# A change to a kernel

A Trainium2 kernel in Tile for eight cores. Each change is traced through the code before it is run; then its result is given, and at the end why.

## The reference

~~~python
import numpy as np
import jax
import jax.numpy as jnp
def _softmax(x, axis=-1):
    return jax.nn.softmax(x, axis=axis)
def _gelu(x):
    return jax.nn.gelu(x, approximate=True)
def _silu(x):
    return jax.nn.silu(x)
def _sigmoid(x):
    return jax.nn.sigmoid(x)
def _layernorm(x, axis=-1, eps=1e-05):
    m = jnp.mean(x, axis=axis, keepdims=True)
    v = jnp.var(x, axis=axis, keepdims=True)
    return (x - m) / jnp.sqrt(v + eps)
def _scatter_add(tgt, idx, src, axis=0):
    return tgt.at[idx].add(src)
def _segment_sum(src, seg, n):
    return jax.ops.segment_sum(src, seg, n)
kernel_name = 'mk_xattn_ffn_d1_seqx_r2_80f759'
def setup_float32(seed: int=0):
    np.random.seed(seed)
    _w = jnp.asarray
    def _rec_inputs():
        import jax
        import jax.numpy as jnp
        _rk = jax.random.key(0)
        x = -0.000125 + 0.9999 * jax.random.normal(jax.random.fold_in(_rk, 1), (8, 100, 512), jnp.float32)
        _lenS = 100 - jax.random.randint(jax.random.fold_in(_rk, 7), (8,), 0, max(1, 100 // 4) + 1, jnp.int32)
        _lenS2 = 722 - jax.random.randint(jax.random.fold_in(_rk, 8), (8,), 0, max(1, 722 // 4) + 1, jnp.int32)
        _ctx_1024P = jax.random.normal(jax.random.fold_in(_rk, 11), (8, 16, 512), jnp.float32)
        _ctx_1024c = jax.random.dirichlet(jax.random.fold_in(_rk, 511), 0.3 * jnp.ones((16,), jnp.float32), (8, 722))
        _ctx_1024t = jnp.einsum('bsk,bkd->bsd', _ctx_1024c, _ctx_1024P)
        _ctx_1024t = _ctx_1024t * jax.lax.rsqrt(jnp.mean(jnp.square(_ctx_1024t)) + 1e-12) * 0.953939
        ctx_1024 = -1.78809e-06 + 0.0312453 * (_ctx_1024t + 0.3 * jax.random.normal(jax.random.fold_in(_rk, 611), (8, 722, 512), jnp.float32))
        return (x, ctx_1024)
    x, ctx_1024 = _rec_inputs()
    def _L0_xattn_setup():
        import jax, jax.numpy as jnp
        import numpy as np
        E, T, H, F = (16, 1024, 512, 2048)
        key = jax.random.key(0)
        kx, k1, k2, k3 = jax.random.split(key, 4)
        s = 1.0 / np.sqrt(H)
        return {'x': jax.random.normal(kx, (E, T, H), dtype=jnp.float32), 'w1': jax.random.normal(k1, (E, F, H), dtype=jnp.float32) * s, 'v1': jax.random.normal(k2, (E, F, H), dtype=jnp.float32) * s, 'w2': jax.random.normal(k3, (E, F, H), dtype=jnp.float32) * s}
    _L0_xattn_all = _L0_xattn_setup()
    _L0_xattn_in = {k: v for k, v in _L0_xattn_all.items() if k in ()}
    del _L0_xattn_all
    def _L0_ffn_setup():
        import jax, jax.numpy as jnp
        import numpy as np
        B, S, D, F, E = (2, 1024, 512, 1024, 16)
        key = jax.random.key(0)
        k = jax.random.split(key, 4)
        scale1 = float(np.sqrt(2.0 / D))
        scale2 = float(np.sqrt(2.0 / F))
        return {'h': jax.random.normal(k[0], (B, S, D), dtype=jnp.float32), 'router_w': jax.random.normal(k[1], (D, E), dtype=jnp.float32) * (1.0 / np.sqrt(D)), 'w1': jax.random.normal(k[2], (E, D, F), dtype=jnp.float32) * scale1, 'b1': jnp.zeros((E, F), dtype=jnp.float32), 'w2': jax.random.normal(k[3], (E, F, D), dtype=jnp.float32) * scale2, 'b2': jnp.zeros((E, D), dtype=jnp.float32)}
    _L0_ffn_all = _L0_ffn_setup()
    _L0_ffn_in = {k: v for k, v in _L0_ffn_all.items() if k in ('router_w', 'w1', 'b1', 'w2', 'b2')}
    del _L0_ffn_all
    return {'x': x, 'ctx_1024': ctx_1024, 'L0_ffn_router_w': _L0_ffn_in['router_w'], 'L0_ffn_w1': _L0_ffn_in['w1'], 'L0_ffn_b1': _L0_ffn_in['b1'], 'L0_ffn_w2': _L0_ffn_in['w2'], 'L0_ffn_b2': _L0_ffn_in['b2']}
def reference_float32(x, ctx_1024, L0_ffn_router_w, L0_ffn_w1, L0_ffn_b1, L0_ffn_w2, L0_ffn_b2):
    import jax
    import jax.numpy as jnp
    def _L0_xattn_ref(x, w1, v1, w2):
        import jax, jax.numpy as jnp
        import numpy as np
        E, T, H, F = (16, 1024, 512, 2048)
        x1 = jnp.einsum('eth,efh->etf', x, w1)
        x2 = jnp.einsum('eth,efh->etf', x, v1)
        h = jax.nn.gelu(x1, approximate=True) * x2
        return jnp.einsum('etf,efh->eth', h, w2)
    def _L0_ffn_ref(h, router_w, w1, b1, w2, b2):
        import jax, jax.numpy as jnp
        import numpy as np
        B, S, D, F, E = (2, 1024, 512, 1024, 16)
        b, s, d = h.shape
        x = h.reshape(-1, d)
        logits = x @ router_w
        assign = jnp.argmax(logits, axis=-1)
        w = jax.nn.sigmoid(jnp.take_along_axis(logits, assign[:, None], axis=1)[:, 0])
        hh = jnp.einsum('nd,edf->nef', x, w1) + b1
        hh = jax.nn.gelu(hh, approximate=False)
        all_out = jnp.einsum('nef,efd->ned', hh, w2) + b2
        out = jnp.take_along_axis(all_out, assign[:, None, None], axis=1)[:, 0, :]
        out = out * w[:, None]
        return out.reshape(b, s, d)
    x = x + _L0_xattn_ref(_layernorm(x, axis=-1), ctx_1024, ctx_1024, ctx_1024)
    x = x + _L0_ffn_ref(_layernorm(x, axis=-1), L0_ffn_router_w, L0_ffn_w1, L0_ffn_b1, L0_ffn_w2, L0_ffn_b2)
    return x
_drawn_inputs = setup_float32
def setup_float32(seed=0):
    import zlib
    import numpy as np
    out = dict(_drawn_inputs(seed))
    spreads = {'L0_ffn_b1': (0.0, 0.416), 'L0_ffn_b2': (0.0, 0.407)}
    factors = {}
    for name, (base, spread) in spreads.items():
        noise = np.random.default_rng([zlib.crc32(name.encode()), seed]).standard_normal(out[name].shape)
        drawn = base * np.exp(spread * noise) if base else spread * noise
        out[name] = jnp.asarray(drawn.astype(out[name].dtype))
    for name, factor in factors.items():
        out[name] = (out[name] * factor).astype(out[name].dtype)
    return out
def setup_inputs():
    return {k: jnp.asarray(v).astype(jnp.bfloat16) for k, v in setup_float32(0).items()}
def reference(**inputs):
    out = reference_float32(**{k: v.astype(jnp.float32) for k, v in inputs.items()})
    return jax.tree.map(lambda v: v.astype(jnp.bfloat16), out)
~~~

## The kernel

This version passes the check below.

~~~python
import concourse.bass as bass
from concourse import mybir
from concourse.expressions import smax, smin
from concourse.replica_groups import get_cc_xor_peer_info
BF = mybir.dt.bfloat16
F32 = mybir.dt.float32
U32 = mybir.dt.uint32
I32 = mybir.dt.int32
ACT = mybir.ActivationFunctionType
ALU = mybir.AluOpType
AX = mybir.AxisListType
ET = mybir.EngineType
G = [list(range(8))]
MESH = ("core_a", "core_b", "hbm")
T, D, S, E, F = 100, 512, 722, 16, 1024
NB = 8
CAP = 256
W = CAP - 2
ROUND = 128
MORE = -(-(NB * T - W) // ROUND)
XW = T + E + 1
LW = 128
def input_shard_spec():
    return {
        "x": (MESH, None, None),
        "ctx_1024": (MESH, None, None),
        "L0_ffn_w1": (MESH, None, None),
        "L0_ffn_b1": (MESH, None),
        "L0_ffn_w2": (MESH, None, None),
    }
def kernel(tc, ins, outs):
    nc = tc.nc
    x, ctx = ins["x"], ins["ctx_1024"]
    rw, w1, b1 = ins["L0_ffn_router_w"], ins["L0_ffn_w1"], ins["L0_ffn_b1"]
    w2, b2 = ins["L0_ffn_w2"], ins["L0_ffn_b2"]
    out = outs[0]
    SB = [min(128, S - 128 * j) for j in range(6)]
    PE, AC, DV = ET.PE, ET.Activation, ET.DVE
    with tc.sbuf_pool(name="sb", bufs=1) as pool, tc.psum_pool(name="ps", bufs=1) as psp, \
            tc.manual_schedule(engines={PE, AC, DV, ET.Pool}):
        def sb(shape, dt, name):
            return pool.tile(shape, dt, name=name)
        def ps(shape, dt, name, bank):
            return psp.tile(shape, dt, name=name, tag=f"b{bank}")
        x_sb = sb([T, D], BF, "x_sb")
        nc.sync.dma_start(out=x_sb[:], in_=x[0])
        xw = sb([128, 4, LW], BF, "xw")
        ctx_sb = sb([128, 6, D], BF, "ctx_sb")
        cf = ctx[0]
        nc.vector.memset(xw[:, :, T + E:], 1.0)
        h = sb([128, 6, LW], BF, "h")
        nc.scalar.dma_start(out=ctx_sb[:, 0:2, :], in_=cf[0:256].rearrange("(q p) d -> p q d", p=128))
        nc.sync.dma_start(out=ctx_sb[:, 2:4, :], in_=cf[256:512].rearrange("(q p) d -> p q d", p=128))
        nc.scalar.dma_start(out=ctx_sb[:, 4, :], in_=cf[512:640])
        rw_sb = sb([128, 4, E], BF, "rw_sb")
        nc.sync.dma_start(out=rw_sb[:], in_=rw[:, :].rearrange("(k p) e -> p k e", p=128))
        nc.sync.dma_start(out=ctx_sb[0:82, 5, :], in_=cf[640:722])
        w1_sb = sb([128, 2, 4, F], BF, "w1_sb")
        w2_sb = sb([128, 2, 8, D], BF, "w2_sb")
        b1_r = sb([16, 128], BF, "b1_r")
        b1_sb = sb([1, 2, F], BF, "b1_sb")
        b2_sb = sb([128, D], BF, "b2_sb")
        zero = sb([128, 512], BF, "zero")
        nc.vector.memset(zero[:], 0.0)
        ones = sb([128, CAP], BF, "ones")
        nc.vector.memset(ones[:], 1.0)
        ones32 = sb([T, 128], F32, "ones32")
        nc.vector.memset(ones32[:], 1.0)
        mhalf = sb([T, 1], F32, "mhalf")
        nc.vector.memset(mhalf[:], -0.5)
        qinc = sb([128, 2 * NB + 1], F32, "qinc")
        nc.vector.memset(qinc[:, 0:1], 1.0)
        qs = sb([128, NB], F32, "qs")
        nc.vector.memset(qs[:], 0.0)
        ohT = sb([128, LW], BF, "ohT")
        nc.vector.memset(ohT[:], 0.0)
        nc.vector.memset(h[:, :, T:], 0.0)
        nc.vector.memset(b2_sb[:], 0.0)
        ctxT = sb([128, 6, 4, 128], BF, "ctxT")
        nc.vector.memset(ctxT[:, 5, :, SB[5]:], 0.0)
        warm_in = sb([128, 1], F32, "warm_in")
        nc.vector.memset(warm_in[:], 0.0)
        dummy = sb([128, 1], F32, "dummy")
        nc.scalar.activation(out=dummy[:], in_=warm_in[:], func=ACT.Gelu_apprx_tanh)
        ident = sb([128, 128], BF, "ident")
        nc.gpsimd.affine_select(out=ident[:], in_=ones[:, :128], pattern=[[-1, 128]], compare_op=ALU.is_equal,
                                fill=0.0, base=0, channel_multiplier=1)
        tri = sb([T, T], BF, "tri")
        nc.gpsimd.affine_select(out=tri[:], in_=ones[:T, :T], pattern=[[1, T]], compare_op=ALU.is_gt,
                                fill=0.0, base=0, channel_multiplier=-1)
        iota_i = sb([128, CAP], I32, "iota_i")
        xall = [sb([128, NB, 256], BF, f"xall{i}") for i in range(2)]
        for i in range(2):
            nc.sync.dma_start(out=xall[i][96:].rearrange("p (a b) f -> p a (b f)", a=4), in_=zero[96:].unsqueeze(1).to_broadcast([32, 4, 512]))
        for e in range(2):
            for i in range(2):
                nc.sync.dma_start(out=w1_sb[:, e, :, i * 512:(i + 1) * 512],
                                  in_=w1[e, :, i * 512:(i + 1) * 512].rearrange("(k p) f -> p k f", p=128))
        nc.sync.dma_start(out=b2_sb[0:E, :], in_=b2[:, :])
        iota0 = sb([T, E], F32, "iota0")
        iotab = sb([128, CAP], BF, "iotab")
        ovf = sb([128, 4, NB * T], BF, "ovf")
        iotac = sb([T, ROUND], BF, "iotac")
        def pool_setup():
            nc.gpsimd.iota(iota_i[:], pattern=[[1, CAP]], base=0, channel_multiplier=0)
            nc.gpsimd.tensor_copy(iota0[:], iota_i[:T, :E])
            nc.gpsimd.tensor_copy(iotab[:], iota_i[:])
            nc.gpsimd.memset(iotab[:, 0:W + 2:W + 1], -1.0)
            nc.gpsimd.memset(ovf[:, :, 0:5 * T + 1:5 * T], 0.0)
            nc.gpsimd.tensor_scalar(out=iotac[:], in0=iota_i[:T, :ROUND], scalar1=1.0, scalar2=None, op0=ALU.add)
        pool_setup()
        def ln_stats(srcs, name):
            st = sb([T, len(srcs), 6], F32, name + "_st")
            for i, src in enumerate(srcs):
                nc.vector.bn_stats(out=st[:, i], in_=src)
            mv = sb([T, 2], F32, name + "_mv")
            nc.vector.bn_aggr(out=mv[:], in_=st[:].rearrange("p a b -> p (a b)"))
            ve = sb([T, 1], F32, name + "_ve")
            nc.vector.tensor_scalar(out=ve[:], in0=mv[:, 1:2], scalar1=1e-5, scalar2=None, op0=ALU.add)
            rstd = sb([T, 1], F32, name + "_rstd")
            pw = nc.gpsimd.tensor_tensor(out=rstd[:], in0=ve[:], in1=mhalf[:], op=ALU.pow)
            nm = sb([T, 1], F32, name + "_nm")
            nc.vector.tensor_scalar(out=nm[:], in0=mv[:, 0:1], scalar1=-1.0, scalar2=None, op0=ALU.mult)
            return mv, rstd, nm, pw
        def warm(n, bank, cols=256):
            z = ps([128, cols], F32, "z", bank)
            for _ in range(n):
                nc.tensor.matmul(z[:], lhsT=zero[:, :128], rhs=zero[:, :cols], start=True, stop=True)
        warm(10, 7)
        xT_ps = ps([128, 4, T], BF, "xT_ps", 3)
        for k in range(4):
            nc.tensor.transpose(xT_ps[:, k], x_sb[:, k * 128:(k + 1) * 128], ident[:T, :T])
        nc.scalar.copy(xw[:, :, :T], xT_ps[:])
        mv1, rstd1, nm1, pw1 = ln_stats([x_sb[:]], "l1")
        nc.sync.dma_start(out=b1_r[:], in_=b1[:, :].rearrange("e (c p) -> (e c) p", p=128))
        nc.sync.dma_start(out=b1_sb[:], in_=b1[:, :].rearrange("(o e) f -> o e f", o=1))
        dg = sb([T, 2, T], F32, "dg")
        nc.vector.tensor_scalar(out=dg[:, 0], in0=ident[:T, :T], scalar1=nm1[:], scalar2=None, op0=ALU.mult)
        mc = sb([128, 2 * T], F32, "mc")
        csn = sb([T, E], F32, "csn")
        x1_ps = [ps([128, 2, XW], F32, f"x1_ps{p}", (4, 5, 3)[p]) for p in range(2)]
        t32 = sb([128, 6, T], F32, "t32")
        g32 = sb([128, 6, T], F32, "g32")
        c32 = sb([128, 6, E + 1], F32, "c32")
        chl = sb([128, 6, 2, E + 1], BF, "chl")
        def ctx_t(j, copy):
            n = SB[j]
            tp = ps([128, 4, 128], BF, "tp", j % 3)
            for k in range(4):
                nc.tensor.transpose(tp[:, k, :n], ctx_sb[:n, j, k * 128:(k + 1) * 128], ident[:n, :n])
            copy(ctxT[:, j, :, :n], tp[:, :, :n])
        def mm1(j):
            for k in range(4):
                nc.tensor.matmul(x1_ps[j // 2][:, j % 2], lhsT=ctxT[:, j, k], rhs=xw[:, k, :XW], start=(k == 0), stop=(k == 3))
        def act1(p, eng):
            xp, s = x1_ps[p], slice(2 * p, 2 * p + 2)
            for i in range(2):
                nc.vector.scalar_tensor_tensor(out=t32[:, 2 * p + i], in0=mc[:, :T], scalar=xp[:, i, T + E:], in1=xp[:, i, :T],
                                               op0=ALU.mult, op1=ALU.add)
            mrb = mc[:, T:2 * T].unsqueeze(1).to_broadcast([128, 2, T])
            nc.vector.tensor_tensor(out=t32[:, s], in0=t32[:, s], in1=mrb, op=ALU.mult)
            def split():
                nc.scalar.copy(c32[:, s], xp[:, :, T:XW])
                nc.scalar.copy(chl[:, s, 0], xp[:, :, T:XW])
            if p:
                split()
            nc.scalar.activation(out=g32[:, s], in_=t32[:, s], func=ACT.Gelu_apprx_tanh)
            if not p:
                split()
            eng.tensor_tensor(out=h[:, s, :T], in0=t32[:, s], in1=g32[:, s], op=ALU.mult)
        def low(s):
            nc.gpsimd.tensor_tensor(out=chl[:, s, 1], in0=c32[:, s], in1=chl[:, s, 0], op=ALU.subtract)
        def x2_part(*js):
            for j in js:
                n = SB[j]
                nc.tensor.matmul(x2_w[:], lhsT=h[:n, j], rhs=ctx_sb[:n, j], start=False, stop=(j == 5))
        def lg_part(*js):
            for j in js:
                n = SB[j]
                for l in range(2):
                    nc.tensor.matmul(lg_w[:], lhsT=h[:n, j], rhs=chl[:n, j, l], start=False, stop=(j == 5 and l == 1))
        vcopy, scopy = nc.vector.tensor_copy, nc.scalar.copy
        nc.vector.tensor_scalar(out=dg[:, 1], in0=ident[:T, :T], scalar1=rstd1[:], scalar2=None, op0=ALU.mult)
        ctx_t(0, scopy)
        ctx_t(1, vcopy)
        ctx_t(2, scopy)
        nc.vector.tensor_copy(xw[:, :, T:T + E], rw_sb[:])
        mc_ps = ps([128, 2 * T], F32, "mc_ps", 3)
        nc.tensor.matmul(mc_ps[:], lhsT=ones32[:], rhs=dg[:], start=True, stop=True)
        nc.vector.tensor_copy(mc[:], mc_ps[:])
        ctx_t(3, scopy)
        mm1(0)
        mm1(1)
        ctx_t(4, scopy)
        ctx_t(5, scopy)
        mm1(2)
        mm1(3)
        x1_ps.append(ps([128, 2, XW], F32, "x1_ps2", 3))
        mm1(4)
        mm1(5)
        act1(0, nc.gpsimd)
        act1(1, nc.gpsimd)
        low(slice(0, 4))
        cs_ps = ps([LW, E], F32, "cs_ps", 6)
        for k in range(4):
            nc.tensor.matmul(cs_ps[:], lhsT=ones[:, :LW], rhs=xw[:, k, T:T + E], start=(k == 0), stop=(k == 3))
        x2_w = ps([LW, D], F32, "x2_ps", 0)
        x2_ps = x2_w[:T]
        nc.tensor.matmul(x2_w[:], lhsT=ident[:T], rhs=x_sb[:], start=True, stop=False)
        lg_w = ps([LW, E + 1], F32, "lg_ps", 4)
        lg_ps = lg_w[:T]
        for k in range(4):
            nc.tensor.matmul(lg_w[:], lhsT=xw[:, k], rhs=xw[:, k, T:XW], start=(k == 0), stop=False)
        act1(2, nc.vector)
        low(slice(4, 6))
        nc.scalar.activation(out=dummy[:], in_=warm_in[:], func=ACT.Gelu)
        nc.vector.tensor_scalar(out=csn[:], in0=cs_ps[:T], scalar1=-1.0 / D, scalar2=None, op0=ALU.mult)
        x2_part(0, 1, 2, 3)
        lg_part(0, 1, 2, 3, 4, 5)
        x2_part(4, 5)
        warm(6, 6, 512)
        oall = sb([T, NB, 2], BF, "oall")
        with tc.collective(replica_groups=G, shared_outs=[oall[:], xall[0][:T], xall[1][:T]], sems=5, stream="o") as cc:
            nm2 = sb([T, 1], F32, "nm2")
            nc.vector.tensor_scalar(out=nm2[:], in0=lg_ps[:, E:], scalar1=-1.0 / D, scalar2=None, op0=ALU.mult)
            lg = sb([T, E], F32, "lg")
            nc.vector.scalar_tensor_tensor(out=lg[:], in0=csn[:], scalar=lg_ps[:, E:], in1=lg_ps[:, :E], op0=ALU.mult, op1=ALU.add)
            sq = sb([T, D], BF, "sq")
            ss = sb([T, 1], F32, "ss")
            nc.scalar.activation(out=sq[:], in_=x2_ps, func=ACT.Square, bias=nm2[:], accum_out=ss[:])
            mx = sb([T, 8], F32, "mx")
            nc.vector.max(mx[:], lg[:])
            mi = sb([T, 8], U32, "mi")
            nc.vector.max_index(mi[:], mx[:], lg[:])
            mif = sb([T, 1], F32, "mif")
            nc.vector.tensor_copy(mif[:], mi[:, 0:1])
            oh = sb([T, E], BF, "oh")
            nc.vector.tensor_scalar(out=oh[:], in0=iota0[:], scalar1=mif[:], scalar2=None, op0=ALU.is_equal)
            var2 = sb([T, 1], F32, "var2")
            nc.gpsimd.tensor_scalar(out=var2[:], in0=ss[:], scalar1=1.0 / D, scalar2=1e-5, op0=ALU.mult, op1=ALU.add)
            rstd2 = sb([T, 1], F32, "rstd2")
            nc.gpsimd.tensor_tensor(out=rstd2[:], in0=var2[:], in1=mhalf[:], op=ALU.pow)
            xn2 = [sb([T, 128], BF, f"xn2{k}") for k in range(4)]
            shift = sb([T, 1], F32, "shift")
            nc.vector.tensor_scalar(out=xn2[0][:], in0=x2_ps[:, :128], scalar1=nm2[:], scalar2=rstd2[:], op0=ALU.add, op1=ALU.mult)
            nc.vector.tensor_tensor(out=shift[:], in0=nm2[:], in1=rstd2[:], op=ALU.mult)
            b1T = sb([128, 16], F32, "b1T")
            bt_ps = ps([128, 16 + T], BF, "bt_ps", 5)
            nc.tensor.transpose(bt_ps[:, :16], b1_r[:], ident[:16, :16])
            nc.tensor.transpose(bt_ps[:E, 16:], oh[:], ident[:T, :T])
            for k in range(1, 4):
                nc.scalar.activation(out=xn2[k][:], in_=x2_ps[:, k * 128:(k + 1) * 128], func=ACT.Identity, scale=rstd2[:], bias=shift[:])
                if k == 1:
                    nc.scalar.copy(ohT[:E, :T], bt_ps[:E, 16:])
                    nc.scalar.copy(b1T[:], bt_ps[:, :16])
            incs = [cc.remote_dma_broadcast_einops(oall[:], oh[:].rearrange("p (s e) -> p s e", s=8), remote_sem=cc.sems[0],
                                                   rearrange="R p S e -> S p R e")]
            xk = [xall[k // 2][:T, :, (k % 2) * 128:(k % 2 + 1) * 128] for k in range(4)]
            for k in range(4):
                incs.append(cc.remote_dma_broadcast_einops(xk[k], xn2[k][:], remote_sem=cc.sems[1 + k], repeat="R p f -> S p R f"))
            for sem, inc, dst in zip(cc.sems, incs, [oall[:]] + xk):
                cc.wait_inc(sem, inc, acquire=[dst])
        part = [sb([128, NB, T], BF, f"part{i}") for i in range(4)]
        yr = [sb([128, NB, T], BF, f"yr{i}") for i in range(4)]
        fall = [sb([T, NB, 256], BF, f"fall{i}") for i in range(2)]
        fin = [sb([T, 256], BF, f"fin{i}") for i in range(2)]
        with tc.collective(replica_groups=G, shared_outs=[t[:] for t in yr + fall], sems=6, stream="r") as cc:
            z = sb([T, 1], F32, "z")
            nc.vector.tensor_scalar(out=z[:], in0=mx[:, 0:1], scalar1=rstd2[:], scalar2=0.5, op0=ALU.mult, op1=ALU.mult)
            th = sb([T, 1], F32, "th")
            gated = nc.scalar.activation(out=th[:], in_=z[:], func=ACT.Tanh)
            def after_tokens(dma):
                tc.add_manual_dep(dma.ins, gated.ins.name,
                                  mybir.DependencyInfo(mybir.DependencyClass.Sync, mybir.DependencyReason.DATA),
                                  reason="the tokens leave first")
            for i in range(2):
                for e in range(2):
                    after_tokens(nc.sync.dma_start(out=w2_sb[:, e, :, i * 256:(i + 1) * 256],
                                                   in_=w2[e, :, i * 256:(i + 1) * 256].rearrange("(k p) f -> p k f", p=128)))
            gps = [ps([128, 2 * CAP], F32, f"gp{k}", (2, 3, 4, 7)[k]) for k in range(4)]
            def clear(k):
                nc.tensor.matmul(gps[k][:], lhsT=zero[:, :128], rhs=zero[:], start=True, stop=True)
            oflat = oall[:].rearrange("p b e -> p e b")
            pc_ps = ps([128, 2, 2 * NB], F32, "pc_ps", 1)
            nc.tensor.matmul(pc_ps[:, 1], lhsT=ones[:T, :128], rhs=oflat, start=True, stop=True)
            nc.tensor.matmul(pc_ps[:T, 0], lhsT=tri[:], rhs=oflat, start=True, stop=True)
            for k in range(4):
                clear(k)
            bb_ps = ps([LW, D], F32, "bb_ps", 5)
            nc.tensor.matmul(bb_ps[:], lhsT=ohT[:], rhs=b2_sb[:], start=True, stop=True)
            nc.vector.tensor_tensor_scan(out=qinc[:, 1:], data0=ones[:, :2 * NB], data1=pc_ps[:, 1], initial=1.0,
                                         op0=ALU.mult, op1=ALU.add)
            oh3 = [oflat[:, e] for e in range(2)]
            q = sb([T, 2 * NB], F32, "q")
            nc.vector.tensor_tensor(out=q[:], in0=pc_ps[:T, 0], in1=qinc[:T, :2 * NB], op=ALU.add)
            edges = sb([1, 8], F32, "edges")
            nc.vector.tensor_scalar(out=edges[:], in0=qinc[0:1, 2::2], scalar1=W + 1.0, scalar2=None, op0=ALU.min)
            fold = sb([T, 1], F32, "fold")
            nc.vector.tensor_scalar(out=fold[:], in0=qinc[:T, NB:NB + 1], scalar1=float(W), scalar2=None, op0=ALU.add)
            q0 = sb([T, NB], F32, "q0")
            q1 = sb([T, NB], F32, "q1")
            fits = sb([T, NB], F32, "fits")
            nc.vector.scalar_tensor_tensor(out=fits[:], in0=q[:, NB:], scalar=float(W), in1=oh3[1], op0=ALU.is_le, op1=ALU.mult)
            nc.vector.tensor_tensor(out=q0[:], in0=q[:, :NB], in1=oh3[0], op=ALU.mult)
            wi = sb([1, 9], I32, "wi")
            nc.vector.tensor_copy(wi[:, 0:4], edges[:, 0:4])
            nc.vector.scalar_tensor_tensor(out=q1[:], in0=q[:, NB:], scalar=fold[:], in1=fits[:], op0=ALU.subtract, op1=ALU.mult)
            nc.vector.tensor_scalar(out=wi[:, 4:8], in0=edges[:, 4:8], scalar1=edges[:, 3:4], scalar2=1.0, op0=ALU.subtract, op1=ALU.add)
            nc.vector.tensor_scalar(out=wi[:, 8:9], in0=qinc[0:1, 2 * NB:], scalar1=-1.0, scalar2=None, op0=ALU.add)
            nc.vector.tensor_tensor(out=qs[:T], in0=q0[:], in1=q1[:], op=ALU.subtract)
            P = sb([128, NB, CAP], BF, "P")
            LAST = 0
            for b in range(NB - 1, -1, -1):
                if b == LAST:
                    dist = sb([128, CAP], BF, f"dist{b}")
                    nc.scalar.activation(out=dist[:], in_=iotab[:], func=ACT.Abs, scale=-1.0, bias=qs[:, b:b + 1])
                    nc.scalar.activation(out=P[:, b], in_=dist[:], func=ACT.Relu, scale=-1.0, bias=1.0)
                else:
                    nc.vector.tensor_scalar(out=P[:, b], in0=iotab[:], scalar1=qs[:, b:b + 1], scalar2=None, op0=ALU.is_equal)
            ci = sb([1, 1], I32, "ci")
            nc.gpsimd.tensor_scalar(out=ci[:], in0=qinc[0:1, 2 * NB:], scalar1=ROUND / 2 - 1.5 - W, scalar2=1.0 / ROUND,
                                    op0=ALU.add, op1=ALU.mult)
            x2 = sb([T, D], F32, "x2")
            nc.scalar.copy(x2[:], x2_ps)
            def load(t, i, n, engines, hi, lo=0):
                _, got = nc.values_load_multi_w_load_instructions(t[0:1, i:i + n], engines=engines, min_val=lo, max_val=hi,
                                                                  skip_runtime_bounds_check_because="bounded where it is made")
                return got
            def shapes(engine, registers, a, b=()):
                engine.move_shape(registers, [[(1, n)] for n in a] + [[(-1, n)] for n in b])
            def side(t, e):
                return t[:, ::-1] if e else t
            gate = sb([T, 1], F32, "gate")
            nc.vector.tensor_scalar(out=gate[:], in0=th[:], scalar1=0.5, scalar2=0.5, op0=ALU.mult, op1=ALU.add)
            res = sb([T, D], F32, "res")
            nc.vector.scalar_tensor_tensor(out=res[:], in0=bb_ps[:T], scalar=gate[:], in1=x2[:], op0=ALU.mult, op1=ALU.add)
            PT = sb([128, 2, NB, T], BF, "PT")
            def slots_to_tokens(m):
                pt = ps([128, NB, T], BF, "pt", m)
                for b in range(NB):
                    nc.tensor.transpose(pt[:, b], P[:T, b, m * 128:(m + 1) * 128], ident[:T, :T])
                nc.vector.tensor_copy(PT[:, m], pt[:])
            xs = [sb([128, 4, CAP], BF, f"xs{e}") for e in range(2)]
            warm(2, 6, 512)
            sr = [[nc.tensor.shape_register(4 * e + i) for i in range(4)] for e in range(2)]
            so = [nc.tensor.shape_register(8 + i) for i in range(2)]
            asr = [nc.scalar.shape_register(i) for i in range(2)]
            shapes(nc.tensor, so, (1, 1))
            *ends, nAB = load(wi, 0, 9, [PE, AC, DV], NB * T)
            shapes(nc.tensor, sr[0], ends[:4])
            shapes(nc.tensor, sr[1], (), ends[4:])
            shapes(nc.scalar, asr, ends[3:4], ends[7:])
            def gather(k, e, pair):
                for b in (2 * pair, 2 * pair + 1):
                    nc.tensor.matmul(side(gps[k][:, :CAP], e).shape_from_register(sr[e][pair]),
                                     lhsT=xall[k // 2][:, b, (k % 2) * 128:(k % 2 + 1) * 128],
                                     rhs=side(P[:, b], e).shape_from_register(sr[e][pair]), start=(b % 2 == 0), stop=(b % 2 == 1))
            P_o = sb([T, NB, ROUND], BF, "P_o")
            q_o = sb([T, NB], F32, "q_o")
            mask = sb([128, 2], F32, "mask")
            xr_o = sb([128, D], BF, "xr_o")
            x_o = sb([128, 4, ROUND], BF, "x_o")
            hr_o = sb([128, 2, F], BF, "hr_o")
            h_o = sb([128, 16, ROUND], BF, "h_o")
            y_o = sb([128, D], BF, "y_o")
            PT_o = sb([128, NB, T], BF, "PT_o")
            sem_o = tc.alloc_semaphore("further")
            def further(rounds, banks):
                V, M, A = nc.vector, nc.tensor, nc.scalar
                phases = []
                def phase(engine, *steps):
                    phases.append((engine, steps))
                def rows_of_tokens():
                    for i in range(2):
                        for b in range(NB):
                            last = M.matmul(banks[0][:, i * 256:(i + 1) * 256], lhsT=P_o[:, b], rhs=xall[i][:T, b],
                                            start=(b == 0), stop=(b == NB - 1))
                    return last
                def expert_of_slot():
                    for b in range(NB):
                        last = M.matmul(banks[1][:, 0:2], lhsT=P_o[:, b], rhs=oall[:, b], start=(b == 0), stop=(b == NB - 1))
                    return last
                def turned(bank, srcs, n, w):
                    for i, src in enumerate(srcs):
                        last = M.matmul(banks[bank][:, i * w:(i + 1) * w], lhsT=src, rhs=ident[:n, :n], start=True, stop=True)
                    return last
                def up(e, i):
                    M.matmul(banks[2 * e + i][:], lhsT=ones[0:1, :ROUND], rhs=b1_sb[:, e, i * 512:(i + 1) * 512], start=True, stop=False)
                    for k in range(4):
                        last = M.matmul(banks[2 * e + i][:], lhsT=x_o[:, k], rhs=w1_sb[:, e, k, i * 512:(i + 1) * 512],
                                        start=False, stop=(k == 3))
                    return last
                def down():
                    for i in range(16):
                        last = M.matmul(banks[0][:], lhsT=h_o[:, i], rhs=w2_sb[:, i // 8, i % 8], start=(i == 0), stop=(i == 15))
                    return last
                def back(c, g):
                    return M.matmul(banks[2 * (c % 2) + g][:, :4 * T], lhsT=y_o[:, c * 128:(c + 1) * 128],
                                    rhs=PT_o[:, 4 * g:4 * g + 4], start=True, stop=True)
                def add(c, g):
                    o = ovf[:, c, 4 * T * g:4 * T * (g + 1)]
                    return V.tensor_tensor(out=o, in0=o, in1=banks[2 * (c % 2) + g][:, :4 * T], op=ALU.add)
                ei = [(e, i) for e in range(2) for i in range(2)]
                phase(V, *[lambda b=b: V.tensor_scalar(out=P_o[:, b], in0=iotac[:], scalar1=q_o[:, b:b + 1], scalar2=None,
                                                       op0=ALU.is_equal) for b in range(NB)])
                phase(M, rows_of_tokens, expert_of_slot,
                      *[lambda g=g: turned(2 + g, [P_o[:, 4 * g + b] for b in range(4)], T, T) for g in range(2)])
                phase(V, lambda: V.tensor_copy(xr_o[:], banks[0][:]), lambda: V.tensor_copy(mask[:], banks[1][:, 0:2]),
                      *[lambda g=g: V.tensor_copy(PT_o[:, 4 * g:4 * g + 4].rearrange("p b t -> p (b t)"), banks[2 + g][:, :4 * T])
                        for g in range(2)])
                phase(M, lambda: turned(0, [xr_o[:, k * 128:(k + 1) * 128] for k in range(4)], 128, 128))
                phase(V, lambda: V.tensor_copy(x_o[:].rearrange("p k n -> p (k n)"), banks[0][:]))
                phase(M, *[lambda e=e, i=i: up(e, i) for e, i in ei])
                phase(A, *[lambda e=e, i=i: A.activation(out=hr_o[:, e, i * 512:(i + 1) * 512], in_=banks[2 * e + i][:],
                                                         func=ACT.Gelu, scale=mask[:, e:e + 1]) for e, i in ei])
                phase(M, *[lambda e=e, i=i: turned(2 * e + i, [hr_o[:, e, i * 512 + c * 128:i * 512 + (c + 1) * 128] for c in range(4)],
                                                   128, 128) for e, i in ei])
                phase(A, *[lambda e=e, i=i: A.copy(h_o[:, 8 * e + 4 * i:8 * e + 4 * i + 4].rearrange("p c n -> p (c n)"),
                                                   banks[2 * e + i][:]) for e, i in ei])
                phase(M, down)
                phase(A, lambda: A.copy(y_o[:], banks[0][:]))
                for half in range(2):
                    cg = [(2 * half + c, g) for c in range(2) for g in range(2)]
                    phase(M, *[lambda c=c, g=g: back(c, g) for c, g in cg])
                    phase(V, *[lambda c=c, g=g: add(c, g) for c, g in cg])
                phase(V, lambda: V.tensor_scalar(out=q_o[:], in0=q_o[:], scalar1=-float(ROUND), scalar2=None, op0=ALU.add))
                total = sum(len(steps) for _, steps in phases)
                with nc.Fori(0, rounds, engines=[PE, AC, DV]) as i:
                    count = 0
                    for engine, steps in phases:
                        engine.wait_ge(sem_o, i * total + count)
                        for step in steps:
                            step().then_inc(sem_o, 1)
                        count += len(steps)
            with tc.If(nAB > W):
                shapes(nc.tensor, so, (5 * T, 3 * T))
                (rounds,) = load(ci, 0, 1, [PE, AC, DV], MORE, 1)
                nc.vector.memset(ovf[:], 0.0)
                nc.vector.tensor_tensor(out=q0[:], in0=q[:, :NB], in1=oh3[0], op=ALU.mult)
                nc.vector.tensor_tensor(out=q1[:], in0=q[:, NB:], in1=oh3[1], op=ALU.mult)
                nc.vector.scalar_tensor_tensor(out=q_o[:], in0=q0[:], scalar=-float(W), in1=q1[:], op0=ALU.add, op1=ALU.add)
                banks = [ps([128, 2 * CAP], F32, "bank_o", k) for k in (5, 6, 0, 1)]
                with tc.tile_critical(name="further", sync_engine=DV):
                    further(rounds, banks)
            for ks in ((0, 1), (2,), (3,)):
                for pair in range(3, -1, -1):
                    for k in ks:
                        for e in range(2):
                            gather(k, e, pair)
            for k in range(4):
                gp = gps[k]
                nc.scalar.activation(out=xs[0][:, k].shape_from_register(asr[0]), in_=gp[:, :CAP].shape_from_register(asr[0]), func=ACT.Copy)
                nc.vector.tensor_copy(xs[1][:, k], gp[:, :CAP])
            slots_to_tokens(0)
            hT = [sb([128, 8, CAP], BF, f"hT{e}") for e in range(2)]
            order = [(c + 1 - e, e) for c in range(-1, 8) for e in range(2) if 0 <= c + 1 - e < 8]
            for n, (c, e) in enumerate(order):
                if n == 11:
                    slots_to_tokens(1)
                i = n % 6
                hp = gps[i][:, :CAP] if i < 4 else ps([128, CAP], F32, "hp", i + 1)[:]
                for k in range(4):
                    nc.tensor.matmul(side(hp, e).shape_from_register(sr[e][3]), lhsT=w1_sb[:, e, k, c * 128:(c + 1) * 128],
                                     rhs=side(xs[e][:, k], e).shape_from_register(sr[e][3]), start=(k == 0), stop=(k == 3))
                nc.scalar.activation(out=side(hT[e][:, c], e).shape_from_register(asr[e]), in_=side(hp, e).shape_from_register(asr[e]),
                                     func=ACT.Gelu, bias=b1T[:, 8 * e + c:8 * e + c + 1])
            ysb = sb([128, 2, 4, 128], BF, "ysb")
            yT = sb([128, 4, CAP], BF, "yT")
            def stage2(c):
                y = gps[c][:, :CAP]
                for e in range(2):
                    for k in range(8):
                        nc.tensor.matmul(side(y, e).shape_from_register(sr[e][3]), lhsT=w2_sb[:, e, k, c * 128:(c + 1) * 128],
                                         rhs=side(hT[e][:, k], e).shape_from_register(sr[e][3]), start=(k == 0), stop=(k == 7))
                nc.vector.tensor_copy(yT[:, c], y)
            def y_rows(c):
                tp = ps([128, 2, 128], BF, "typ", c % 2)
                for m in range(2):
                    nc.tensor.transpose(tp[:, m], yT[:, c, m * 128:(m + 1) * 128], ident[:])
                scopy(ysb[:, :, c], tp[:])
            def ungather(c):
                for g, (b0, bz) in enumerate(((0, 5), (5, NB))):
                    up = ps([128, bz - b0, T], F32, "up", ((2, 3), (4, 5), (6, 2), (3, 4))[c][g])
                    for m in range(2):
                        nc.tensor.matmul(up[:], lhsT=ysb[:, m, c], rhs=PT[:, m, b0:bz], start=(m == 0), stop=False)
                    o = ovf[:, c, b0 * T:bz * T]
                    nc.tensor.matmul(up[:].rearrange("p b t -> p (b t)").shape_from_register(so[g]), lhsT=ident[:],
                                     rhs=o.shape_from_register(so[g]), start=False, stop=True)
                    (vcopy if g else scopy)(part[c][:, b0:bz], up[:])
            stage2(0)
            stage2(1)
            y_rows(0)
            stage2(2)
            y_rows(1)
            ungather(0)
            stage2(3)
            y_rows(2)
            ungather(1)
            y_rows(3)
            ungather(2)
            ungather(3)
            def to_rank0(H):
                sem = cc.sems[4 + H]
                scopy(fall[H][:, 0], fin[H][:])
                for arm in tc.SwitchCoreId([ET.Pool, ET.SP], n=128):
                    r = arm.logical % 8
                    peers = [get_cc_xor_peer_info(arm.logical - r + q, q, node_id_4=arm.node_id_4) for q in range(8)]
                    if r == 0:
                        cc.wait_inc(sem, sum(bin(p.peer_dma_mask).count("1") for p in peers[1:]), acquire=[fall[H][:]])
                        nc.sync.dma_start(out=out[:, :, H * 256:(H + 1) * 256].rearrange("b t d -> t b d"), in_=fall[H][:])
                    else:
                        p = peers[r]
                        cc.remote_dma(fall[H][:, r], fin[H][:], remote_sem=sem, pid=p.peer_pid,
                                      routing_id=p.peer_routing_id, dma_engine_mask=p.peer_dma_mask)
            for c in range(4):
                inc = cc.remote_dma_broadcast_einops(yr[c][:], part[c][:], remote_sem=cc.sems[c], rearrange="R p S f -> S p R f")
                cc.wait_inc(cc.sems[c], inc, acquire=[yr[c][:]])
            for p, bank in (((0, 1), 7), ((2,), 0), ((3,), 1)):
                sm = ps([T, len(p), 128], F32, "sm", bank)
                for j, c in enumerate(p):
                    for b in range(NB):
                        nc.tensor.matmul(sm[:, j], lhsT=yr[c][:, b], rhs=ident[:], start=(b == 0), stop=(b == NB - 1))
                lo, hi, H = p[0] * 128, (p[-1] + 1) * 128, p[0] // 2
                nc.vector.scalar_tensor_tensor(out=fin[H][:, lo - 256 * H:hi - 256 * H], in0=sm[:].rearrange("t c d -> t (c d)"),
                                               scalar=gate[:], in1=res[:, lo:hi], op0=ALU.mult, op1=ALU.add)
                if p[-1] % 2:
                    to_rank0(H)
~~~

## The check

Each version is built for the chip and then run in the instruction-level simulator with its race detector on. The run must end, and the outputs must be finite and agree with the reference within bounds. A version can fail by a data race, a semaphore race, a deadlock, NaN or inf, wrong values, a read of memory that it has not written, or a refusal by the build. The simulator fills memory that was never written with NaN and refuses most reads of bytes that still belong to an earlier tile. Tile gives a tile its slot at its first write; tiles of one tag take their slots in the order in which the code first writes them, while other ready work may be reordered; a deadlock over slots is found when the kernel is built. The race detector takes semaphore waits and drains, with what follows from them, as order. Queue order serves between TensorE's matmuls and transposes, except in the row-tile case below; on another engine it does not order a compute instruction's write after an earlier compute instruction's read, whatever the distance. It also counts as data races, when nothing orders them, two engines on one PSUM bank and 32-partition quadrant, reads included; two matmuls from different row tiles of one tiling mode into one bank and quadrant; and two Pool instructions in which different Q7 cores both read or both write the same 16 partitions, the cores being counted from each operand's start partition. A wait on an engine's compute instruction covers its earlier compute instructions. Most reads of SBUF or PSUM bytes last written under another tensor's name are refused, padding included.

## Change 1, to the kernel above

~~~diff
--- before.py
+++ after.py
@@ -15,7 +15,7 @@
 T, D, S, E, F = 100, 512, 722, 16, 1024
 NB = 8
 CAP = 256
-W = CAP - 2
+W = 64
 ROUND = 128
 MORE = -(-(NB * T - W) // ROUND)
 XW = T + E + 1
~~~

### Trace

1. The diff has one hunk: `W = CAP - 2` (254) becomes `W = 64`. `CAP` stays 256. Touched uses: `MORE`, the `iotab` memset, `edges`, `fold`, `fits`, `ci`, `tc.If(nAB > W)`, and `q_o`. No tile shape, PSUM tag or semaphore is altered.

2. `MORE = -(-(800 - 64) // 128)` is ceil(5.75) = 6, formerly 5. It is only the upper bound in `load(ci, 0, 1, ..., MORE, 1)`. `ci` is (n + 1 + 62.5 - 64)/128 = (n - 0.5)/128. If the conversion rounds to nearest, n = 65 gives 0.504, so 1; n = 192 gives 1.496, so 1; n = 800 gives 6.25, so 6. Values of n above 64 stay inside [1, 6].

3. `memset(iotab[:, 0:W + 2:W + 1], -1.0)` now hits columns 0 and 65 (0:66:65), formerly 0 and 255. Both are in bounds. Columns 66 to 255 keep their own numbers, so they can now match a `qs` above 65.

4. Do expert-0 tokens past 64 do damage? `q0` is not clipped, so a token at position 70 sets column 70 of `P`. `edges` is clipped at 65, so expert 0's gather covers columns 0 to 64 at most and leaves 70 out. Column 70 of each `gps` bank holds zeros from `clear(k)`, unless the reversed side reaches it. For ordinary counts the term through `PT` is therefore zero, and the further rounds carry the token. This one is harmless there.

5. Where do expert-1 tokens go? The scan starts at 1, so `qinc[NB]` is 1 + n0 and expert 1's `q` runs from n0 + 1. `fold` is 1 + n0 + 64. The first such token has `q1` = n0 + 1 - (n0 + 65) = -64, hence `qs` = 64. The next gets 63, and the last fitting one (`q` = 64) gets n0 + 1. With n0 = 40 and n1 = 50, slots 64 down to 41 are taken by 24 tokens, and `P` has its ones in those columns.

6. Does the reversed side reach these columns? `side(t, e)` is `t[:, ::-1]` over the full 256 columns of `P[:, b]` and `gps[k][:, :CAP]`, so it starts at column 255. Its length is `edges[7] - edges[3] + 1` = 65 - 41 + 1 = 25, covering columns 255 to 231. In the unchanged code slot 254 is the second column from the end, with one dummy at 255, so length and slots agree. Here columns 231 to 255 of `P` are zero in this example, and slots 41 to 64 are outside. Even the longest length, 65, reaches only column 191, never 64.

7. What do those slots receive afterwards? Expert 0 writes columns 0 to 40 only (`ends[3]` = 41). Columns 41 to 64 of the gather stay zero. The `hp` matmuls and `stage2` use the same two ranges, so `y` in 41 to 64 of each `gps[c]` is still the cleared zero. The Trainium skill's PSUM page says `first_mm` clears bits but not data, so unwritten columns keep those zeros. `yT` copies them, finite.

8. Do further rounds rescue these tokens? `q_o` is `q - W`. For the 24 tokens `q` is 41 to 64, so `q_o` is -23 to 0, while `iotac` holds 1 to 128. None match. `rows_of_tokens` therefore never picks them up. Their part stays zero, and `fin` gives only x2 plus gate times b2.

9. Could the routing hide this? It needs every core to have either n0 of at least 64 or no expert-1 token among the first 64. The 800 tokens spread over 16 experts average 50 per expert. Eight cores all escaping is improbable even with uneven routing. Where n is at most 64, every expert-1 token of that core is lost.

10. Does anything earlier stop the run? The `If` body waits on `sem_o` at `i * total + count` before each phase, and every step increments once, so the rounds are ordered from phase to phase. Its `ovf` memset covers all bytes read under `so`. The counts loaded into registers are bounded by 65 or 800. `xs[1]` is copied from fully cleared banks, so no unwritten byte or NaN enters.

11. Weighed: the displacement of expert 1's slots from its reversed window follows on any schedule and yields finite, wrong rows. The more frequently taken overflow branch is a smaller, only possible risk. The forecast is wrong values.

Verdict before the run: it gives wrong values (chance of passing: 4 in 100).

### Result

The version gave wrong values.

~~~text
AssertionError: relative error 1.350186e-01 > 2e-2
assert 0.1350186143555781 < 0.02
~~~

## Trying a fix

Steps 5 to 8 found it: `fold` places expert 1 from slot 64 down, `side` reads from column 255, hence `relative error 1.350186e-01 > 2e-2`. The line `W = 64` set it off. `fold` and the `iotab` marks must follow `CAP`, keeping the limit of 64.

~~~diff
--- before.py
+++ after.py
@@ -106,5 +106,5 @@
             nc.gpsimd.tensor_copy(iota0[:], iota_i[:T, :E])
             nc.gpsimd.tensor_copy(iotab[:], iota_i[:])
-            nc.gpsimd.memset(iotab[:, 0:W + 2:W + 1], -1.0)
+            nc.gpsimd.memset(iotab[:, 0:CAP:CAP - 1], -1.0)
             nc.gpsimd.memset(ovf[:, :, 0:5 * T + 1:5 * T], 0.0)
             nc.gpsimd.tensor_scalar(out=iotac[:], in0=iota_i[:T, :ROUND], scalar1=1.0, scalar2=None, op0=ALU.add)
@@ -297,5 +297,5 @@
             nc.vector.tensor_scalar(out=edges[:], in0=qinc[0:1, 2::2], scalar1=W + 1.0, scalar2=None, op0=ALU.min)
             fold = sb([T, 1], F32, "fold")
-            nc.vector.tensor_scalar(out=fold[:], in0=qinc[:T, NB:NB + 1], scalar1=float(W), scalar2=None, op0=ALU.add)
+            nc.vector.tensor_scalar(out=fold[:], in0=qinc[:T, NB:NB + 1], scalar1=float(CAP - 2), scalar2=None, op0=ALU.add)
             q0 = sb([T, NB], F32, "q0")
             q1 = sb([T, NB], F32, "q1")
~~~

Expert 1 now fills slots 254 down to at least 191, which its reversed lengths of at most 65 cover, with 255 as dummy. An expert-0 token past 64 marks a column whose `yT` stays zero, and a fitting expert-1 token implies n0 below 64, so the two cannot clash. The rounds still take q from 65 up. The remaining risk is a hidden fault in the `If` branch, now used far more often; its counts hold by arithmetic. Chance of passing: 88 in 100.

The patched version passed the check.

The run confirms that the two hunks together bring the values within the bound; the patched version was not run on a chip. It cures the fault, keeps `W = 64` whole and adds no order. The cause's "must follow `CAP`" is too strong: `side` could begin its reversed view at column `W + 1` instead. Neither hunk was tested alone. By the code the `iotab` one matters only where a core has at least 255 expert-0 tokens: the 255th would match column 255, which expert 1's window always covers. The run does not show that this occurs.

## Why change 1 failed

The code decides the case: a slot number and the view that gathers it have to be anchored at the same end. `side` anchors expert 1 at the end of the buffer, so its first slot has to be `CAP - 2`, whatever the limit `W` is. Before the change `W` was itself `CAP - 2`, and one constant served both as limit and as anchor. The addressing is plain arithmetic, so a chip would compute the same wrong values (not run).

The trace in hindsight. The forecast was right. Steps 5, 6 and 8 decided it. Step 4 stands: expert 0's window stops at 64 and expert 1's reaches down to column 191 at the lowest, so column 70 is left out, in the patched version too. Step 9 stands. Its average of 50 per expert is plain arithmetic, 800 / 16; only how the tokens spread around it was a guess, and the result settles that expert-1 tokens were lost.

To carry over. When a capacity constant is cut loose from a buffer's width, check every reversed or end-anchored view of that buffer: the slot numbers follow the constant, while a bare `[::-1]` still starts at the buffer's last column.
